# A change to a kernel

A Trainium2 kernel in Tile for eight cores. Each change is traced through the code before it is run; then its result is given, and at the end why.

## The inputs

From the reference program:

~~~python
kernel_name = 'mk_seq_preln_d1_jaxref_r4_1837bf'
_drawn_inputs = setup_float32
def setup_float32(seed: int=0):
    np.random.seed(seed)
    _w = jnp.asarray
    def _L0_attn_setup():
        import jax, jax.numpy as jnp
        import numpy as np
        MAX_WAVELENGTH = 10000.0
        NEG_INF = -1000000000.0
        def apply_rope(x):
            S, D = (x.shape[1], x.shape[-1])
            inv_freq = 1.0 / MAX_WAVELENGTH ** (jnp.arange(0, D, 2, dtype=jnp.float32) / D)
            t = jnp.arange(S, dtype=jnp.float32)[:, None] * inv_freq[None, :]
            emb = jnp.concatenate([t, t], axis=-1)
            cos = jnp.cos(emb)[None, :, None, :].astype(x.dtype)
            sin = jnp.sin(emb)[None, :, None, :].astype(x.dtype)
            x1, x2 = jnp.split(x, 2, axis=-1)
            rotated = jnp.concatenate([-x2, x1], axis=-1)
            return x * cos + rotated * sin
        key = jax.random.key(0)
        k1, k2, k3 = jax.random.split(key, 3)
        B, S, dim = (2, 512, 256)
        x = jax.random.normal(k1, (B, S, dim), dtype=jnp.float32)
        w_qkv = jax.random.normal(k2, (dim, 3 * dim), dtype=jnp.float32) * dim ** (-0.5)
        w_proj = jax.random.normal(k3, (dim, dim), dtype=jnp.float32) * dim ** (-0.5)
        b_proj = jnp.zeros((dim,), dtype=jnp.float32)
        return {'x': x, 'w_qkv': w_qkv, 'w_proj': w_proj, 'b_proj': b_proj}
    _L0_attn_in = _L0_attn_setup()
    def _L0_ffn_setup():
        import jax, jax.numpy as jnp
        import numpy as np
        INPUT_SIZE = 256
        OUTPUT_SIZE = 256
        key = jax.random.key(0)
        kx, kt, kp, ktn, kpn = jax.random.split(key, 5)
        x = jax.random.normal(kx, (8, 512, INPUT_SIZE), dtype=jnp.float32)
        theta = jax.random.normal(kt, (INPUT_SIZE, OUTPUT_SIZE), dtype=jnp.float32) * 0.02
        phi = jax.random.normal(kp, (INPUT_SIZE, OUTPUT_SIZE), dtype=jnp.float32) * 0.02
        theta_noise = jax.random.normal(ktn, (INPUT_SIZE, OUTPUT_SIZE), dtype=jnp.float32) * 0.01
        phi_noise = jax.random.normal(kpn, (INPUT_SIZE, OUTPUT_SIZE), dtype=jnp.float32) * 0.01
        return {'x': x, 'theta': theta, 'phi': phi, 'theta_noise': theta_noise, 'phi_noise': phi_noise}
    _L0_ffn_in = _L0_ffn_setup()
    _d = {'L0_attn_x': _L0_attn_in['x'], 'L0_attn_w_qkv': _L0_attn_in['w_qkv'], 'L0_attn_w_proj': _L0_attn_in['w_proj'], 'L0_attn_b_proj': _L0_attn_in['b_proj'], 'L0_ffn_theta': _L0_ffn_in['theta'], 'L0_ffn_phi': _L0_ffn_in['phi'], 'L0_ffn_theta_noise': _L0_ffn_in['theta_noise'], 'L0_ffn_phi_noise': _L0_ffn_in['phi_noise']}
    _x0 = _d['L0_attn_x']
    _d['L0_attn_x'] = jax.random.normal(jax.random.fold_in(jax.random.key(0), 1), (4, 2048, 256), dtype=_x0.dtype)
    del _x0
    return _d
def setup_float32(seed=0):
    import zlib
    import numpy as np
    out = dict(_drawn_inputs(seed))
    spreads = {'L0_attn_b_proj': (0.0, 0.1)}
    factors = {'L0_ffn_theta': 8.0, 'L0_ffn_theta_noise': 8.0}
    for name, (base, spread) in spreads.items():
        noise = np.random.default_rng([zlib.crc32(name.encode()), seed]).standard_normal(out[name].shape)
        drawn = base * np.exp(spread * noise) if base else spread * noise
        out[name] = jnp.asarray(drawn.astype(out[name].dtype))
    for name, factor in factors.items():
        out[name] = (out[name] * factor).astype(out[name].dtype)
    return out
def setup_inputs():
    return {k: jnp.asarray(v).astype(jnp.bfloat16) for k, v in setup_float32(0).items()}
~~~

## The kernel

This version passes the check below. Parts that the changes do not touch are left out, as marked.

~~~python
from contextlib import ExitStack
import numpy as np
import concourse.bass as bass
from concourse import mybir
from concourse.replica_groups import get_cc_xor_peer_info
FP32 = mybir.dt.float32
BF16 = mybir.dt.bfloat16
I32 = mybir.dt.int32
ACT = mybir.ActivationFunctionType
ALU = mybir.AluOpType
ENG = mybir.EngineType
S = 2048
D = 256
H = 16
HD = 16
NCH = 4
TWO_PI = 6.283185307179586
SUM_LO = 1e-20
SUM_HI = 1e20
def input_shard_spec():
    return {"L0_attn_x": (("core_a", "core_b"), None, None)}
def _tables():
    import ml_dtypes
    bf = ml_dtypes.bfloat16
    inv = 1.0 / 10000.0 ** (np.arange(0, HD, 2, dtype=np.float64) / HD)
    ang = np.arange(S, dtype=np.float64)[None, :] * np.concatenate([inv, inv])[:, None]
    ext = np.tile(np.concatenate([np.cos(ang), np.sin(ang)], 0), (4, 1)).astype(bf)
    own = np.stack([ext[:, p::2] for p in range(2)])
    k = np.arange(128)[:, None]
    j = np.arange(64)[None, :]
    mask = np.stack([2 * j + p >= k for p in range(2)]).astype(bf)
    qpos = 2 * np.arange(256).reshape(2, 128).T[:, :, None]
    mask2 = np.stack([np.arange(512)[None, None, :] <= qpos + p for p in range(2)]).astype(bf)
    eye16 = np.eye(16)
    ssum = np.kron(np.eye(4), np.block([[eye16, eye16], [eye16, eye16]]))
# ... lines 36 to 40 left out
def kernel(tc, ins, outs):
# ... lines 42 to 53 left out
    with (
        tc.sbuf_pool(name="const", bufs=1) as cst,
        tc.sbuf_pool(name="work", bufs=2) as wk,
        tc.sbuf_pool(name="pt", bufs=8) as ptp,
        tc.psum_pool(name="spool", bufs=3) as sps,
        tc.psum_pool(name="accp", bufs=1) as accps,
        tc.psum_pool(name="bgp", bufs=1) as bgps,
        ExitStack() as stack,
    ):
        stack.enter_context(tc.manual_schedule(engines={ENG.Activation, ENG.PE, ENG.DVE, ENG.Pool}))
        xs = [cst.tile([128, 4, D], BF16, name=f"xs{c}") for c in range(NCH)]
        rope = [cst.tile([128, 512], BF16, name=f"rope{c}") for c in range(NCH)]
        ropeq = [cst.tile([128, 256], BF16, name=f"ropeq{c}") for c in range(NCH)]
        early_sb = cst.tile([128, 260], BF16, name="early_sb")
        ident, ssum, sel = early_sb[:, 0:128], early_sb[:, 128:256], early_sb[:, 256:260]
        mask = cst.tile([128, 64], BF16, name="mask")
        mask2 = cst.tile([128, 2, 512], BF16, name="mask2")
        w_sb = cst.tile([128, 2, 3 * D], BF16, name="w_sb")
        wp_sb = cst.tile([128, 4, D], BF16, name="wp_sb")
        b_sb = cst.tile([1, D], BF16, name="b_sb")
        bb_sb = cst.tile([128, D], BF16, name="bb_sb")
        onec = cst.tile([128, 1], BF16, name="onec")
        nc.vector.memset(onec[:], 1.0)
        ones = cst.tile([1, 128], BF16, name="ones")
        nc.vector.memset(ones[:], 1.0)
        th = cst.tile([128, 4, 2, D], BF16, name="th")
        xown = cst.tile([128, 8, D], BF16, name="xown")
        zero = cst.tile([128, 512], BF16, name="zero")
        nc.vector.memset(zero[:], 0.0)
        mhalf = cst.tile([128, 4], FP32, name="mhalf")
# ... lines 84 to 86 left out
        def load_x(c, n=1):
            w = 4 // n
            for i in range(n):
                nc.sync.dma_start(
                    out=xs[c][:, i * w : i * w + w, :], in_=xv[:, 4 * c + i * w : 4 * c + i * w + w, :]
                )
        def load_rope(c):
            nc.sync.dma_start(out=rope[c][:], in_=rope_d[:, c * 512 : c * 512 + 512])
            nc.sync.dma_start(
                out=ropeq[c][:],
                in_=own_d[bass.ds(par, 1), :, c * 256 : c * 256 + 256].rearrange("q p n -> (q p) n"),
            )
        def load_x0(eng, i):
            eng.dma_start(out=xs[0][:, 2 * i : 2 * i + 2, :], in_=xv[:, 2 * i : 2 * i + 2, :])
# ... lines 101 to 104 left out
        nc.scalar.dma_start(out=early_sb[:], in_=early_d[:])
        for i, nm in enumerate(["L0_ffn_theta", "L0_ffn_theta_noise", "L0_ffn_phi", "L0_ffn_phi_noise"]):
            eng = nc.sync if i < 2 else nc.scalar
            eng.dma_start(out=th[:, i, :, :], in_=ins[nm].rearrange("(k p) n -> p k n", p=128))
        nc.scalar.dma_start(out=w_sb[:, :, 512:768], in_=wv3[:, :, 512:768])
# ... lines 110 to 113 left out
        nc.sync.dma_start(out=mask[:], in_=mask_d[bass.ds(par, 1), :, :].rearrange("q p n -> (q p) n"))
        for c in range(1, NCH):
            load_x(c)
            load_rope(c)
        nc.sync.dma_start(out=xown[:], in_=xo[bass.ds(par, 1), :, :, :].rearrange("q r t d -> (q r) t d"))
        nc.sync.dma_start(out=mask2[:], in_=mask2_d[bass.ds(par, 1), :, :, :].rearrange("q p t n -> (q p) t n"))
        warm = sps.tile([128, 2, 512], FP32, name="s")
        for i in range(8):
            nc.tensor.matmul(warm[:, i % 2, :], lhsT=zero[:, 0:128], rhs=zero[:], start=True, stop=True)
        wext = cst.tile([128, 2, 32, 32], BF16, name="wext")
        def expand_w():
            for kt in range(2):
                wv = w_sb[:, kt, 0:512].rearrange("p (h d) -> p h d", d=16)
                nc.vector.tensor_copy(wext[:, kt, :, 0:16], wv)
                nc.vector.tensor_copy(wext[:, kt, :, 24:32], wv[:, :, 0:8])
                nc.vector.tensor_scalar(wext[:, kt, :, 16:24], wv[:, :, 8:16], -1.0, None, ALU.mult)
        def wx(kind, kt, g):
            return wext[:, kt, 16 * kind + 4 * g : 16 * kind + 4 * g + 4, :].rearrange("p h d -> p (h d)")
        cs = cst.tile([128, 2, 2, D], BF16, name="cs")
        tf = [wk.tile([128, 512], FP32, name=f"tf{k}", bufs=1) for k in range(2)]
        tn = [wk.tile([128, 512], I32, name=f"tn{k}", bufs=1) for k in range(2)]
        half = wk.tile([128, 512], FP32, name="half", bufs=1)
        ang = {}
        def angle_sum():
            ang["ps"] = ps = sps.tile([128, 2, 512], FP32, name="s")
            for k in range(2):
                for j in range(2):
                    nc.tensor.matmul(
                        ps[:, k, :],
                        lhsT=ident,
                        rhs=th[:, 2 * k + j, :, :].rearrange("p a n -> p (a n)"),
                        start=j == 0,
                        stop=j == 1,
                    )
        def angle_round(k):
            nc.scalar.activation(tn[k][:], ang["ps"][:, k, :], ACT.Copy, scale=1.0 / TWO_PI)
        def angle_wrap(k):
            nc.vector.scalar_tensor_tensor(tf[k][:], tn[k][:], -TWO_PI, ang["ps"][:, k, :], ALU.mult, ALU.add)
        def angle_sin(k):
            if k == 0:
                nc.scalar.activation(half[:], tf[0][:], ACT.Sin, scale=0.5)
            else:
                nc.scalar.activation(cs[:, :, 1, :], tf[1][:].rearrange("p (a n) -> p a n", a=2), ACT.Sin)
        def angle_cos():
            h2 = half[:].rearrange("p (a n) -> p a n", a=2)
            nc.vector.scalar_tensor_tensor(cs[:, :, 0, :], h2, 2.0, h2, ALU.mult, ALU.mult)
        def load_late_weights():
            nc.gpsimd.memset(wp_sb[:], 0.0)
            for h in range(4):
                nc.gpsimd.dma_start(
                    out=wp_sb[32 * h : 32 * h + 16, :, :],
                    in_=wproj.rearrange("(g h d) n -> h d g n", g=4, h=4)[h],
                )
            nc.gpsimd.dma_start(out=b_sb[:], in_=bproj.rearrange("(o n) -> o n", o=1))
            nc.gpsimd.dma_start(out=bb_sb[:], in_=bproj.rearrange("(o n) -> o n", o=1).broadcast_to([128, D]))
        xnT = [cst.tile([128, 2, 512], BF16, name=f"xnT{c}") for c in range(NCH)]
        kx = [cst.tile([128, 4, 512], BF16, name=f"kx{c}") for c in range(NCH)]
        qx = [cst.tile([128, 4, 256], BF16, name=f"qx{c}") for c in range(NCH)]
        vx = [cst.tile([128, 4, H, 32], BF16, name=f"vx{c}") for c in range(NCH)]
        rbuf = cst.tile([128, 4, 8, 2, D], BF16, name="rbuf")
        def ln_stats(src, n, tag):
            st = wk.tile([128, n, 6], FP32, name=f"st{tag}")
            mv = wk.tile([128, n, 2], FP32, name=f"mv{tag}")
            for i in range(n):
                nc.vector.bn_stats(st[:, i, :], src(i))
            for i in range(n):
                nc.vector.bn_aggr(mv[:, i, :], st[:, i, :])
            rs = wk.tile([128, n], FP32, name=f"rs{tag}")
            nc.gpsimd.tensor_scalar(rs[:], mv[:, :, 1], 1e-5, None, ALU.add)
            nc.gpsimd.tensor_tensor(rs[:], rs[:], mhalf[:, 0:n], ALU.pow)
            return mv, rs
        def sbank(dt=FP32):
            return sps.tile([128, 2, 512] if dt == FP32 else [128, 2, 1024], dt, name="s")
        turn = [0]
        def bank(early, dt=FP32):
            turn[0] += 1
            if early and turn[0] % 2:
                return sbank(dt)[:, 0, :]
            return bgps.tile([128, 512] if dt == FP32 else [128, 1024], dt, name="bg")[:]
        def prep_tasks(c, early):
            xn = wk.tile([128, 4, D], BF16, name="xn")
            qe = wk.tile([128, 4, 256], BF16, name="qe")
            sv = {}
            def stats():
                sv["s"] = ln_stats(lambda i: xs[c][:, i, :], 4, "a")
            def apply():
                mv, rs = sv["s"]
                for i in range(4):
                    eng = nc.vector if c == 0 or (c == 1 and i < 2) else nc.gpsimd
                    eng.tensor_scalar(
                        xn[:, i, :], xs[c][:, i, :], mv[:, i, 0:1], rs[:, i : i + 1], ALU.subtract, ALU.mult
                    )
            def vinit():
                nc.gpsimd.memset(vx[c][:, :, :, 17:32], 0.0)
                nc.gpsimd.memset(vx[c][:, :, :, 16:17], 1.0)
            def tr():
                tp = bank(early, BF16).rearrange("p (a t n) -> p a t n", a=2, t=4)
                for dt in range(2):
                    for t in range(4):
                        nc.tensor.transpose(tp[:, dt, t, :], xn[:, t, dt * 128 : dt * 128 + 128], ident)
                flat = xnT[c][:].rearrange("p a n -> p (a n)")
                src = tp.rearrange("p a t n -> p (a t n)")
                (nc.scalar.copy if c == 1 else nc.vector.tensor_copy)(flat, src)
            def k_mm(g, dst=None):
                sv["k"] = kp = bank(early) if dst is None else dst
                for dt in range(2):
                    nc.tensor.matmul(kp, lhsT=wx(1, dt, g), rhs=xnT[c][:, dt, :], start=dt == 0, stop=dt == 1)
            def k_mul(g):
                nc.vector.tensor_mul(kx[c][:, g, :], sv["k"], rope[c][:])
            def k(g):
                k_mm(g)
                k_mul(g)
            def q1(gp):
                qp = bank(early)
                for j in range(2):
# ... lines 229 to 241 left out
            def q2(gp):
# ... lines 243 to 249 left out
                )
                dst = qx[c][:, 2 * gp : 2 * gp + 2, :].rearrange("p g n -> p (g n)")
                if (c, gp) in ((0, 1), (1, 0)):
                    nc.scalar.copy(dst, qs)
                else:
                    nc.vector.tensor_copy(dst, qs)
            def v_mm(tp, dst=None):
                sv["v"] = vp = bank(early) if dst is None else dst
                for t in range(2):
                    for dt in range(2):
                        nc.tensor.matmul(
                            vp[:, t * 256 : t * 256 + 256],
                            lhsT=xnT[c][:, dt, (2 * tp + t) * 128 : (2 * tp + t) * 128 + 128],
                            rhs=w_sb[:, dt, 512:768],
                            start=dt == 0,
                            stop=dt == 1,
                        )
            def v_copy(tp):
                nc.vector.tensor_copy(
                    vx[c][:, 2 * tp : 2 * tp + 2, :, 0:16], sv["v"].rearrange("p (b h d) -> p b h d", b=2, d=16)
                )
            def v(tp):
                v_mm(tp)
                v_copy(tp)
            return dict(stats=stats, apply=apply, vinit=vinit, tr=tr, k=k, k_mm=k_mm, k_mul=k_mul, q1=q1, q2=q2, v=v, v_mm=v_mm, v_copy=v_copy)
        ob = {}
        on = {}
        acc2 = accps.tile([128, 2, 256], FP32, name="acc")
        tok = [slice(t * 128, t * 128 + 128) for t in range(2)]
        def attn_steps(c, g):
            b = 4 * c
            steps = []
            last = c == NCH - 1 and g == 3
            if last:
                full = lambda t: [([(4 * j + i, 128 * t, 128 * t + 128, 128 * i) for i in range(4)], []) for j in range(c)]
                steps += [([(b, 0, 128, 0), (b + 1, 64, 128, 128)], [(0, 2)])] + full(0)
                steps += [
                    (
                        [(b, 128, 256, 0), (b + 1, 128, 256, 128), (b + 2, 128, 256, 256), (b + 3, 192, 256, 384)],
                        [(256, 2)],
                    )
                ] + full(1)
                ends = {c: 0, 2 * c + 1: 1}
                begins = (0, c + 1)
            else:
                for jp in range(2 * c):
                    steps.append(([(2 * jp, 0, 256, 0), (2 * jp + 1, 0, 256, 256)], []))
                steps.append(([(b, 0, 256, 0), (b + 1, 64, 256, 256), (b + 3, 192, 256, 448)], [(0, 4), (448, 1)]))
                steps.append(([(b + 2, 128, 256, 0)], [(0, 1)]))
                ends = {}
                begins = (0,)
            res = []
            if g == 0:
                ob[c] = wk.tile([128, 4, 256], BF16, name="ob")
            for n, (step, masks) in enumerate(steps):
                width = step[-1][3] + step[-1][2] - step[-1][1]
                pts = []
                def score(hp, step=step, width=width, pts=pts):
                    sp = sbank()
                    for kb, lo, hi, col in step:
                        for hh in range(2):
                            r0 = 32 * (2 * hp + hh)
                            nc.tensor.matmul(
                                sp[:, hh, col : col + hi - lo],
                                lhsT=kx[kb // 4][r0 : r0 + 32, g, (kb % 4) * 128 : (kb % 4) * 128 + 128],
                                rhs=qx[c][r0 : r0 + 32, g, lo:hi],
                                start=True,
                                stop=True,
                                tile_position=(r0, 0),
                            )
                    pt = ptp.tile([128, 2, 512], BF16, name="pt")
                    nc.scalar.activation(pt[:, :, 0:width], sp[:, :, 0:width], ACT.Exp, scale=0.25)
                    pts.append(pt)
                def maskit(masks=masks, pts=pts):
                    for pt in pts:
                        for col, k in masks:
                            if k == 1:
                                p = pt[:, :, col : col + 64]
                                m = mask[:].unsqueeze(1).broadcast_to([128, 2, 64])
                            else:
                                p = pt[:, :, col : col + 128 * k]
                                p = p.rearrange("p h (s n) -> p h s n", s=2)[:, :, :, 0:64]
                                m = mask[:].unsqueeze(1).unsqueeze(1).broadcast_to([128, 2, 2, 64])
                            nc.vector.tensor_tensor(p, p, m, ALU.mult)
                def value(n=n, step=step, pts=pts):
                    acc = acc2[:, g % 2, :]
                    order = [(i, h) for i in range(len(step)) for h in range(4)]
                    if last:
                        order.sort(key=lambda o: o[1] // 2)
                    for i, h in order:
                        kb, lo, hi, col = step[i]
                        nc.tensor.matmul(
                            acc[32 * h : 32 * h + 32, lo:hi],
                            lhsT=vx[kb // 4][:, kb % 4, 4 * g + h, :],
                            rhs=pts[h // 2][:, h % 2, col : col + hi - lo],
                            start=n in begins and i == 0,
                            stop=(n in ends or n == len(steps) - 1) and i == len(step) - 1,
                            tile_position=(0, 32 * h),
                            skip_group_check=True,
                        )
                    if n in ends:
                        sl = tok[ends[n]]
                        nc.vector.tensor_copy(ob[c][:, g, sl], acc[:, sl])
                    elif n == len(steps) - 1:
                        nc.vector.tensor_copy(ob[c][:, g, :], acc)
                res.append((score, maskit, value))
            return res
        okay = cst.tile([128, 2, 16], BF16, name="okay")
        nc.gpsimd.memset(okay[:], 1.0)
        def check_sums(rec):
            m, n = rec.shape[1:]
            ok = okay[:, 0:m, 0:n]
            for lim, op in ((1.0 / SUM_HI, ALU.is_ge), (1.0 / SUM_LO, ALU.is_le)):
                eq = wk.tile([128, 2, 16], BF16, name="eq")
                nc.gpsimd.tensor_scalar(eq[:, 0:m, 0:n], rec, lim, None, op)
                nc.gpsimd.tensor_tensor(ok, ok, eq[:, 0:m, 0:n], ALU.mult)
        flag = cst.tile([1, 16], I32, name="flag")
        nc.gpsimd.memset(flag[:], 0)
        flags = cst.tile([1, 8, 16], I32, name="flags")
        nc.gpsimd.memset(flags[:], 0)
        idle = cst.tile([1, 16], BF16, name="idle")
        idles = cst.tile([1, 8, 16], BF16, name="idles")
        nc.gpsimd.memset(idles[:], 0.0)
        anyflag = cst.tile([1, 1], I32, name="anyflag")
        us = {}
        def unsafe_min():
            us["red"] = red = wk.tile([128, 1], BF16, name="red")
            nc.vector.tensor_reduce(red[:], okay[:].rearrange("p t h -> p (t h)"), mybir.AxisListType.X, ALU.min)
        def unsafe_last(step, rec=None):
            if step == 0:
                us["rec"] = rec
                us["lim"] = lim = wk.tile([128, 1, 4], BF16, name="lim", bufs=1)
                nc.vector.tensor_scalar(lim[:], rec[:], 1.0 / SUM_HI, 1.0 / SUM_LO, ALU.max, ALU.min)
            elif step == 1:
                eq = wk.tile([128, 1, 4], BF16, name="eql", bufs=1)
                us["num"] = num = wk.tile([128, 1], FP32, name="num", bufs=1)
                nc.vector.scalar_tensor_tensor(
                    eq[:], us["lim"][:], 1.0, us["rec"][:], ALU.mult, ALU.is_equal, accum_out=num[:]
                )
            else:
                nc.vector.scalar_tensor_tensor(us["red"][:], us["num"][:], 3.5, us["red"][:], ALU.is_ge, ALU.mult)
        def unsafe_flag(cnt):
            nc.tensor.matmul(cnt, lhsT=us["red"][:], rhs=onec[:], start=True, stop=True)
            nc.scalar.activation(flag[:, 0:1], cnt, ACT.Copy, bias=128.0, scale=-1.0)
        def share_flag():
            cc = col["cc"]
            cc.remote_dma_broadcast_einops(flags[:], flag[:], remote_sem=cc.sems[-1], repeat="R p f -> S p R f")
        def any_flag():
            cc = col["cc"]
            cc.wait_inc(cc.sems[-1], 16, acquire=[flags[:]])
            nc.vector.tensor_reduce(anyflag[:], flags[:, :, 0], mybir.AxisListType.X, ALU.max)
        def redo(c, t):
            acc = wk.tile([128, 4, 128], BF16, name="redo_o", bufs=1)
            sc = wk.tile([128, 2048], FP32, name="redo_s", bufs=1)
            pr = wk.tile([128, 2048], BF16, name="redo_p", bufs=1)
            neg = wk.tile([128, 512], FP32, name="half", bufs=1)
            nk = 512 * c + 512
            nc.vector.tensor_scalar(neg[:], mask2[:, t, :], -1.0, 1e30, ALU.add, ALU.mult)
            for g in range(4):
                for h in range(4):
                    r0 = 32 * h
                    for j in range(c + 1):
                        sp = bank(False)
                        nc.tensor.matmul(
                            sp,
                            lhsT=qx[c][r0 : r0 + 32, g, t * 128 : t * 128 + 128],
                            rhs=kx[j][r0 : r0 + 32, g, :],
                            start=True,
                            stop=True,
                            tile_position=(r0, 0),
                        )
                        dst = sc[:, j * 512 : j * 512 + 512]
                        if j < c:
                            nc.vector.tensor_copy(dst, sp)
                        else:
                            nc.vector.tensor_mul(dst, sp, mask2[:, t, :])
                            nc.vector.tensor_add(dst, dst, neg[:])
                    mx = wk.tile([128, 1], FP32, name="redo_x")
                    nc.vector.tensor_reduce(mx[:], sc[:, 0:nk], mybir.AxisListType.X, ALU.max)
                    nc.vector.tensor_scalar(mx[:], mx[:], -0.25, None, ALU.mult)
                    ls = wk.tile([128, 1], FP32, name="redo_l")
                    nc.scalar.activation(
                        pr[:, 0:nk], sc[:, 0:nk], ACT.Exp, bias=mx[:, 0:1], scale=0.25, accum_out=ls[:]
                    )
                    nc.vector.reciprocal(ls[:], ls[:])
                    nc.vector.tensor_scalar(pr[:, 0:nk], pr[:, 0:nk], ls[:, 0:1], None, ALU.mult)
                    op = bank(False)
                    for j in range(c + 1):
                        tp = sbank(BF16)[:, 0, 0:512]
                        for b in range(4):
                            col = j * 512 + b * 128
                            nc.tensor.transpose(tp[:, b * 128 : b * 128 + 128], pr[:, col : col + 128], ident)
                        pT = wk.tile([128, 512], BF16, name="redo_t")
                        nc.vector.tensor_copy(pT[:], tp)
                        for b in range(4):
                            nc.tensor.matmul(
                                op[r0 : r0 + 32, 0:128],
                                lhsT=vx[j][:, b, 4 * g + h, :],
                                rhs=pT[:, b * 128 : b * 128 + 128],
                                start=j == 0 and b == 0,
                                stop=j == c and b == 3,
                                tile_position=(0, r0),
                            )
                    nc.vector.tensor_copy(acc[r0 : r0 + 32, g, :], op[r0 : r0 + 32, 0:128])
            again = finish(c, t, acc)
            for k in ("proj", "center", "flip", "ffn", "total", "root", "close"):
                again[k]()
        def fallback():
            val = nc.values_load(anyflag[0:1, 0:1], min_val=0, max_val=128)
            with tc.If(val != 0, preferred_fallthrough_block=False):
                cc = col["cc"]
                nc.gpsimd.memset(rbuf[0:1].rearrange("p b t q d -> p (b t q) d")[:, :, 0:1], 0.0)
                nc.gpsimd.tensor_copy(idle[:], rbuf[0:1, 0, 0, 0, 0:16])
                cc.remote_dma_broadcast_einops(idles[:], idle[:], remote_sem=cc.sems[5], repeat="R p f -> S p R f")
                cc.wait_inc(cc.sems[5], 16, acquire=[idles[:]], block_collective=True)
                nc.gpsimd.tensor_copy(rbuf[0:1, 0, :, 0, 0:1], idles[0:1, :, 0:1])
                for c in range(NCH):
                    for t in range(2):
                        redo(c, t)
                send(4, range(8), nc.gpsimd)
        def row_sums(dst, c, gs, ts=range(2)):
            for t in ts:
                for i, g in enumerate(gs):
                    nc.tensor.matmul(
                        dst[:, t, 4 * i : 4 * i + 4], lhsT=ob[c][:, g, tok[t]], rhs=sel, start=True, stop=True
                    )
        def spread_rec(dst, rec, i, t):
            for h in range(4):
                nc.tensor.matmul(
                    dst[32 * h : 32 * h + 32, :],
                    lhsT=rec[:, t, 4 * i + h : 4 * i + h + 1].broadcast_to([128, 32]),
                    rhs=ident,
                    start=True,
                    stop=True,
                    tile_position=(0, 32 * h),
                )
        def norm(c, gs):
            st = {}
            def n1():
                n = 4 * len(gs)
                lp = bank(False)[:, 0:32].rearrange("p (t h) -> p t h", t=2)
                row_sums(lp, c, gs)
                st["rec"] = rec = wk.tile([128, 2, 16], BF16, name="rec")
                with nc.allow_low_precision("bf16 like the probabilities"):
                    nc.vector.reciprocal(rec[:, :, 0:n], lp[:, :, 0:n])
                check_sums(rec[:, :, 0:n])
            def n2(gp):
                if gp[0] == 0:
                    on[c] = wk.tile([128, 4, 256], BF16, name="on")
                bp = bank(False)
                for i, g in enumerate(gp):
                    for t in range(2):
                        spread_rec(bp[:, i * 256 + t * 128 : i * 256 + t * 128 + 128], st["rec"], g, t)
                n = len(gp)
                nc.vector.tensor_mul(
                    on[c][:, gp[0] : gp[0] + n, :],
# ... lines 506 to 509 left out
        def finish(c, t, again=None):
            st = {}
            tt = 2 * c + t
            def proj(gs=range(4)):
                if gs[0] == 0:
                    st["pp"] = bank(False)[:, 0:256]
                    nc.tensor.matmul(st["pp"], lhsT=ones[:], rhs=b_sb[:], start=True, stop=False)
                for g in gs:
                    nc.tensor.matmul(
                        st["pp"],
                        lhsT=on[c][:, g, t * 128 : t * 128 + 128] if again is None else again[:, g, :],
                        rhs=wp_sb[:, g, :],
                        start=False,
                        stop=g == 3,
                    )
            def center():
                st["x1"] = x1 = wk.tile([128, D], FP32, name=f"x1{t}")
                nc.vector.tensor_add(x1[:], st["pp"], xown[:, tt, :])
                bs = wk.tile([128, 6], FP32, name=f"bs{t}")
                mv = wk.tile([128, 2], FP32, name=f"mw{t}")
                nc.vector.bn_stats(bs[:], x1[:])
                nc.vector.bn_aggr(mv[:], bs[:])
                st["xc"] = xc = wk.tile([128, D], BF16, name=f"xc{t}")
                nc.vector.tensor_scalar(xc[:], x1[:], mv[:, 0:1], None, ALU.subtract)
                st["rs"] = rs = wk.tile([128, 1], FP32, name=f"rt{t}")
                nc.gpsimd.tensor_scalar(rs[:], mv[:, 1:2], 1e-5, None, ALU.add)
                nc.gpsimd.tensor_tensor(rs[:], rs[:], mhalf[:, 0:1], ALU.pow)
            def flip():
                tp = bank(False, BF16)[:, 0:256]
                for dt in range(2):
                    nc.tensor.transpose(tp[:, dt * 128 : dt * 128 + 128], st["xc"][:, dt * 128 : dt * 128 + 128], ident)
                st["xT"] = wk.tile([128, 2, 128], BF16, name=f"xT{t}")
                nc.vector.tensor_copy(st["xT"][:].rearrange("p a n -> p (a n)"), tp)
            def ffn():
# ... lines 544 to 552 left out
                st["sq"] = sq = wk.tile([128, 512], FP32, name=f"sq{t}", bufs=1)
                f = wk.tile([128, 512], FP32, name="f", bufs=1)
                nc.vector.tensor_copy(f[:], fp)
                nc.gpsimd.tensor_tensor(sq[:], f[:], f[:], ALU.mult)
            def total():
                st["v"] = v = wk.tile([128, D], FP32, name=f"v{t}", bufs=1)
                nc.vector.scalar_tensor_tensor(
                    v[:], st["sq"][:, 0:256], 1e-30, st["sq"][:, 256:512], ALU.max, ALU.add
                )
            def root():
                v = st["v"]
                y = wk.tile([128, D], FP32, name=f"y{t}", bufs=1)
                w = wk.tile([128, D], FP32, name=f"yw{t}", bufs=1)
                yi = y[:].bitcast(I32)
                nc.vector.tensor_scalar(yi, v[:].bitcast(I32), 1, None, ALU.logical_shift_right)
                nc.vector.tensor_scalar(yi, yi, -1.0, float(0x5F3759DF), ALU.mult, ALU.add)
                st["y"], st["w"] = y, w
                if again is not None or (c, t) != (2, 1):
                    for _ in range(2):
                        nc.gpsimd.tensor_tensor(w[:], y[:], y[:], ALU.mult)
# ... lines 573 to 575 left out
                    nc.gpsimd.tensor_tensor(v[:], v[:], y[:], ALU.mult)
            def newton(last):
                v, y, w = st["v"], st["y"], st["w"]
                nc.vector.tensor_tensor(w[:], y[:], y[:], ALU.mult)
                nc.vector.scalar_tensor_tensor(w[:], w[:], -0.5, v[:], ALU.mult, ALU.mult)
                nc.vector.scalar_tensor_tensor(y[:], w[:], 1.5, y[:], ALU.add, ALU.mult)
                if last:
                    nc.vector.tensor_tensor(v[:], v[:], y[:], ALU.mult)
            def close():
                nc.vector.scalar_tensor_tensor(
                    rbuf[:, 0, tt, 0, :], st["v"][:], st["rs"][:, 0:1], st["x1"][:], ALU.mult, ALU.add
                )
            return dict(proj=proj, center=center, flip=flip, ffn=ffn, total=total, root=root, newton=newton, close=close)
        wpc = cst.tile([128, 4, D], BF16, name="wpc")
        xb = cst.tile([128, 2, D], FP32, name="xb")
        xcT = cst.tile([128, 2, 2, 128], BF16, name="xcT")
        def center_weights():
            ws = wk.tile([128, 4], FP32, name="ws", bufs=1)
            nc.vector.tensor_reduce(ws[:], wp_sb[:], mybir.AxisListType.X, ALU.add)
            nc.vector.tensor_scalar(ws[:], ws[:], 1.0 / D, None, ALU.mult)
            for g in range(4):
                nc.gpsimd.tensor_scalar(wpc[:, g, :], wp_sb[:, g, :], ws[:, g : g + 1], None, ALU.subtract)
        xcs = {}
        def add_own():
            for t in range(2):
                nc.gpsimd.tensor_tensor(xb[:, t, :], xown[:, 6 + t, :], bb_sb[:], ALU.add)
        def center_own():
            st = wk.tile([128, 2, 6], FP32, name="st_own", bufs=1)
            mv = wk.tile([128, 2, 2], FP32, name="mv_own", bufs=1)
            xcs["x"] = xc = wk.tile([128, 4, D], BF16, name="xn")
            for t in range(2):
                nc.vector.bn_stats(st[:, t, :], xb[:, t, :])
            for t in range(2):
                nc.vector.bn_aggr(mv[:, t, :], st[:, t, :])
                nc.gpsimd.tensor_scalar(xc[:, t, :], xb[:, t, :], mv[:, t, 0:1], None, ALU.subtract)
        def flip_own():
            tp = bank(False, BF16)[:, 0:512].rearrange("p (t a n) -> p t a n", t=2, a=2)
            for t in range(2):
                for dt in range(2):
                    nc.tensor.transpose(tp[:, t, dt, :], xcs["x"][:, t, dt * 128 : dt * 128 + 128], ident)
            nc.vector.tensor_copy(xcT[:], tp)
        class Tail:
            def __init__(self):
                self.st = [{}, {}]
                self.pT, self.var, self.fp, self.dir = ([None] * 2 for _ in range(4))
            def sums(self, t, dst):
                row_sums(dst, 3, [3], [t])
                self.st[t]["rec"] = rec = wk.tile([128, 1, 4], BF16, name=f"rec3{t}", bufs=1)
                with nc.allow_low_precision("bf16 like the probabilities"):
                    nc.vector.reciprocal(rec[:, 0, :], dst[:, t, :])
            def norm(self, t, dst):
                spread_rec(dst, self.st[t]["rec"], 0, 0)
                nc.vector.tensor_mul(on[3][:, 3, tok[t]], dst, ob[3][:, 3, tok[t]])
            def flipped(self, t, gs, dst=None):
                if gs[0] == 0:
                    dst = bank(False) if dst is None else dst
                    self.pT[t] = dst[:, 0:256].rearrange("p (a n) -> p a n", a=2)
                    self.var[t] = dst[:, 256:257]
# ... lines 634 to 643 left out
            def direct(self, t, gs):
                for g in gs:
                    nc.tensor.matmul(
                        self.dir[t],
                        lhsT=on[3][:, g, t * 128 : t * 128 + 128],
                        rhs=wp_sb[:, g, :],
                        start=g == 0,
                        stop=g == 3,
                        skip_group_check=True,
                    )
            def squares(self, t):
                self.st[t]["sqx"] = sqx = wk.tile([128, 2, 128], BF16, name="sqx")
                if t == 0:
                    nc.vector.tensor_mul(sqx[:], self.st[t]["xT"][:], self.st[t]["xT"][:])
                else:
                    nc.scalar.activation(sqx[:], self.st[t]["xT"][:], ACT.Square)
            def spread(self, t):
                var = self.var[t]
                for dt in range(2):
                    nc.tensor.matmul(
                        var, lhsT=self.st[t]["sqx"][:, dt, :], rhs=onec[:], start=dt == 0, stop=dt == 1
                    )
                self.st[t]["rs"] = rs = wk.tile([128, 1], FP32, name=f"rt{t}")
                nc.vector.tensor_scalar(rs[:], var, 1.0 / D, 1e-5, ALU.mult, ALU.add)
            def evac(self, t):
                self.st[t]["xT"] = xT = wk.tile([128, 2, 128], BF16, name=f"xT{t}")
                nc.vector.tensor_add(xT[:], self.pT[t], xcT[:, t])
            def ffn(self, t, dst=None):
                self.fp[t] = fp = [bank(False)] if dst is None else dst
                w = D // len(fp)
                for i, d in enumerate(fp):
                    for dt in range(2):
                        nc.tensor.matmul(
                            d[:, 0 : 2 * w].rearrange("p (a n) -> p a n", a=2),
                            lhsT=self.st[t]["xT"][:, dt, :],
                            rhs=cs[:, dt, :, i * w : i * w + w],
                            start=dt == 0,
                            stop=dt == 1,
                        )
            def square(self, t):
                self.st[t]["sq"] = []
                for i, d in enumerate(self.fp[t]):
                    n = 512 // len(self.fp[t])
                    sq = wk.tile([128, 512], FP32, name=("sq0", "sq1", "f")[t + i], bufs=1)
                    nc.scalar.activation(sq[:, 0:n], d[:, 0:n], ACT.Square)
                    self.st[t]["sq"].append(sq)
            def total(self, t):
                self.st[t]["v"] = []
                w = D // len(self.fp[t])
                for i, sq in enumerate(self.st[t]["sq"]):
                    v = wk.tile([128, D], FP32, name=("v0", "v1", "y1")[t + i], bufs=1)[:, 0:w]
                    nc.vector.scalar_tensor_tensor(v, sq[:, 0:w], 1e-30, sq[:, w : 2 * w], ALU.max, ALU.add)
                    self.st[t]["v"].append(v)
                    if i == 0:
                        nc.vector.reciprocal(self.st[t]["rs"][:], self.st[t]["rs"][:])
            def root(self, t):
                for v in self.st[t]["v"]:
                    nc.scalar.activation(v, v, ACT.Sqrt, scale=self.st[t]["rs"][:, 0:1])
            def close(self, t):
                w = D // len(self.fp[t])
                for i, v in enumerate(self.st[t]["v"]):
                    cols = slice(i * w, i * w + w)
                    nc.vector.tensor_tensor(rbuf[:, 0, 6 + t, 0, cols], v, self.st[t]["x1"][:, cols], ALU.add)
            def resid(self, t):
                self.st[t]["x1"] = x1 = wk.tile([128, D], FP32, name=f"x1{t}")
                nc.vector.tensor_add(x1[:], self.dir[t], xb[:, t, :])
        T = Tail()
        ov = out.rearrange("b (t r q) d -> r b t (q d)", q=2, r=128)
        col = {}
        def open_collective():
            col["cc"] = stack.enter_context(
                tc.collective(replica_groups=[list(range(8))], shared_outs=[rbuf[:], flags[:], idles[:]], sems=7)
            )
# ... lines 717 to 719 left out
        def send(i, ts, eng=nc.sync):
            cc = col["cc"]
            for arm in tc.SwitchCoreId([ENG.Pool, ENG.SP]):
                r = arm.logical % 8
                if r == 0:
                    if i == 0:
                        cc.wait_entry_barrier(synchronizes=[rbuf[:], flags[:], idles[:]])
                    cc.wait_inc(cc.sems[i], n_inc * len(ts), acquire=[rbuf[:, :, ts[0] : ts[-1] + 1]])
                    for t in ts:
                        eng.dma_start(
                            out=ov[:, :, t, :], in_=rbuf[:, :, t].rearrange("p b q d -> p b (q d)")
                        )
                else:
                    to = get_cc_xor_peer_info(arm.logical, r, node_id_4=arm.node_id_4)
                    for t in ts:
# ... lines 735 to 742 left out
        P = [prep_tasks(c, c < 2) for c in range(NCH)]
        F = [[finish(c, t) for t in range(2)] for c in range(NCH - 1)]
# ... lines 745 to 756 left out
        angle_sin(1)
        P[0]["q1"](0)
        kv = sbank()
        P[0]["k_mm"](0, kv[:, 0, :])
# ... lines 761 to 766 left out
        N = {c: norm(c, [0, 1, 2, 3]) for c in range(3)}
        N3 = norm(3, [0, 1, 2])
        def fin(c, key):
            for t in range(2):
                F[c][t][key]()
        def f1(c, t):
            F[c][t]["proj"]()
            F[c][t]["center"]()
        def last_sums():
            T.sums(0, bank(False)[:, 0:8].rearrange("p (t h) -> p t h", t=2))
            check_sums(T.st[0]["rec"][:])
        def run(f):
            if isinstance(f[0], dict):
                f[0][f[1]](*f[2:])
            else:
                f[0](*f[1:])
        def value_now(i):
            flow[i][0][2]()
        def tail_a():
            A = sbank()[:, 0, :]
            T.dir[0] = A[:, 0:256]
            T.var[0] = A[:, 511:512]
            T.spread(0)
        def last_norm():
            T.norm(0, bank(False)[:, 0:128])
        late = {
            (2, 16): [(fin, 0, "total"), (fin, 0, "root")],
            (3, 11): [(fin, 1, "total"), (fin, 1, "root")],
# ... lines 795 to 801 left out
        plan = {
            0: {
                0: [(P[0], "k", 1), (P[0], "v", 1)],
                1: [(P[1], "stats")],
                2: [(P[0], "q1", 1), (P[0], "k", 2)],
                3: [(P[0], "q2", 1), (P[1], "apply")],
                4: [(P[0], "k", 3), (P[2], "vinit"), (P[3], "vinit"), (load_late_weights,)],
                5: [(P[1], "tr")],
                6: [(P[1], "q1", 0), (P[1], "k", 0)],
                7: [(P[1], "q2", 0)],
            },
            1: {
                0: [(P[1], "v", 0)],
                1: [(P[1], "v", 1), (P[1], "q1", 1)],
                2: [(P[1], "k", 1)],
                3: [(P[1], "q2", 1)],
                4: [(P[1], "k", 2)],
                5: [(P[1], "k", 3)],
                6: [(P[2], "stats"), (P[2], "apply")],
                9: [(N[0][0],)],
                10: [(N[0][1], [0, 1])],
                11: [(N[0][1], [2, 3])],
                12: [(P[2], "tr"), (angle_cos,)],
                13: [(P[2], "q1", 0)],
                14: [(P[2], "k", 0)],
                15: [(P[2], "q2", 0)],
            },
            2: {
                0: [(P[2], "v", 0)],
                1: [(f1, 0, 0)],
                2: [(P[2], "v", 1)],
                3: [(f1, 0, 1)],
                4: [(P[2], "q1", 1)],
                5: [(F[0][0], "flip"), (center_weights,)],
                6: [(P[2], "k", 1)],
                7: [(P[2], "q2", 1)],
                8: [(F[0][1], "flip")],
                9: [(N[1][0],)],
                10: [(N[1][1], [0, 1])],
                11: [(N[1][1], [2, 3])],
                12: [(F[0][0], "ffn")],
                13: [(P[2], "k", 2), (P[3], "stats")],
                14: [(F[0][1], "ffn"), (P[3], "apply")],
                15: [(P[2], "k", 3)],
                17: [(f1, 1, 0)],
                19: [(P[3], "tr")],
                20: [(f1, 1, 1)],
                21: [(P[3], "q1", 0), (open_collective,)],
                22: [(P[3], "k", 0)],
                23: [(P[3], "q2", 0)],
            },
            3: {
                0: [(P[3], "v", 0), (add_own,)],
                1: [(F[1][0], "flip")],
                2: [(P[3], "v", 1)],
                3: [(F[1][1], "flip"), (center_own,)],
                4: [(P[3], "q1", 1)],
                5: [(F[1][0], "ffn")],
                6: [(P[3], "k", 1), (fin, 0, "close")],
                7: [(P[3], "q2", 1)],
                8: [(F[1][1], "ffn")],
                9: [(N[2][0],)],
                10: [(N[2][1], [0, 1])],
                11: [(N[2][1], [2, 3])],
                12: [(P[3], "k", 2)],
                16: [(flip_own,)],
                14: [(P[3], "k", 3)],
                17: [(f1, 2, 0)],
                18: [(f1, 2, 1)],
                19: [(F[2][0], "flip")],
                20: [(F[2][1], "flip")],
                23: [(fin, 1, "close"), (send, 0, range(4))],
                21: [(F[2][0], "ffn")],
                22: [(F[2][1], "ffn")],
                26: [(N3[0],)],
                27: [(N3[1], [0, 1])],
                28: [(N3[1], [2])],
                29: [(last_sums,), (fin, 2, "close"), (send, 1, range(4, 6))],
                30: [(T.flipped, 0, range(4)), (T.evac, 0), (T.squares, 0)],
            },
        }
        flow = []
        for c in range(NCH):
            i = 0
            for g in range(4):
                for step in attn_steps(c, g):
                    flow.append((step, plan[c].get(i, []), late.get((c, i), [])))
                    i += 1
        for i, (step, tasks, after) in enumerate(flow):
            step[0](0)
            step[0](1)
            for f in tasks:
                run(f)
            if i >= 1:
                flow[i - 1][0][1]()
            if i >= 2 and i - 2 != len(flow) - 5:
                flow[i - 2][0][2]()
            for f in after:
                run(f)
        unsafe_min()
        flow[-1][0][2]()
        T.square(0)
        nc.scalar.preload_act_table_set("sqrt_and_others")
        T.dir[1] = acc2[:, 0, :]
        B = sbank()[:, 0, :]
        C = sbank()[:, 0, :]
        T.flipped(1, [0], B)
        T.sums(1, C[:, 0:8].rearrange("p (t h) -> p t h", t=2))
        unsafe_last(0, T.st[1]["rec"])
        T.flipped(1, [1, 2])
        T.total(0)
        T.root(0)
# ... lines 914 to 938 left out
~~~

## The check

Each version is built for the chip and then run in the instruction-level simulator with its race detector on. The run must end, and the outputs must be finite and agree with the reference within bounds. A version can fail by a data race, a semaphore race, a deadlock, NaN or inf, wrong values, a read of memory that it has not written, or a refusal by the build. The simulator fills memory that was never written with NaN and refuses most reads of bytes that still belong to an earlier tile. Tile gives a tile its slot at its first write; tiles of one tag take their slots in the order in which the code first writes them, while other ready work may be reordered; a deadlock over slots is found when the kernel is built.

## Change 1, to the kernel above

~~~diff
--- before.py
+++ after.py
@@ -274,6 +274,7 @@
             return dict(stats=stats, apply=apply, vinit=vinit, tr=tr, k=k, k_mm=k_mm, k_mul=k_mul, q1=q1, q2=q2, v=v, v_mm=v_mm, v_copy=v_copy)
         ob = {}
         on = {}
+        shared = {}
         acc2 = accps.tile([128, 2, 256], FP32, name="acc")
         tok = [slice(t * 128, t * 128 + 128) for t in range(2)]
         def attn_steps(c, g):
@@ -295,7 +296,10 @@
                 for jp in range(2 * c):
                     steps.append(([(2 * jp, 0, 256, 0), (2 * jp + 1, 0, 256, 256)], []))
                 steps.append(([(b, 0, 256, 0), (b + 1, 64, 256, 256), (b + 3, 192, 256, 448)], [(0, 4), (448, 1)]))
-                steps.append(([(b + 2, 128, 256, 0)], [(0, 1)]))
+                if g % 2 == 0 and (c, g) != (NCH - 1, 2):
+                    steps.append(([(b + 2, 128, 256, 0), (b + 2, 128, 256, 128)], [(0, 2)]))
+                elif g % 2 == 0:
+                    steps.append(([(b + 2, 128, 256, 0)], [(0, 1)]))
                 ends = {}
                 begins = (0,)
             res = []
@@ -304,20 +308,24 @@
             for n, (step, masks) in enumerate(steps):
                 width = step[-1][3] + step[-1][2] - step[-1][1]
                 pts = []
-                def score(hp, step=step, width=width, pts=pts):
+                short = not last and step[0][0] == b + 2
+                if short:
+                    shared[c, g] = shared[c, g + 1] = pts
+                def score(hp, step=step, width=width, pts=pts, short=short):
                     sp = sbank()
                     for kb, lo, hi, col in step:
+                        gg = g + 1 if short and col else g
                         for hh in range(2):
                             r0 = 32 * (2 * hp + hh)
                             nc.tensor.matmul(
                                 sp[:, hh, col : col + hi - lo],
-                                lhsT=kx[kb // 4][r0 : r0 + 32, g, (kb % 4) * 128 : (kb % 4) * 128 + 128],
-                                rhs=qx[c][r0 : r0 + 32, g, lo:hi],
+                                lhsT=kx[kb // 4][r0 : r0 + 32, gg, (kb % 4) * 128 : (kb % 4) * 128 + 128],
+                                rhs=qx[c][r0 : r0 + 32, gg, lo:hi],
                                 start=True,
                                 stop=True,
                                 tile_position=(r0, 0),
                             )
-                    pt = ptp.tile([128, 2, 512], BF16, name="pt")
+                    pt = wk.tile([128, 2, 256], BF16, name="ptb", bufs=4) if short else ptp.tile([128, 2, 512], BF16, name="pt")
                     nc.scalar.activation(pt[:, :, 0:width], sp[:, :, 0:width], ACT.Exp, scale=0.25)
                     pts.append(pt)
                 def maskit(masks=masks, pts=pts):
@@ -331,17 +339,20 @@
                                 p = p.rearrange("p h (s n) -> p h s n", s=2)[:, :, :, 0:64]
                                 m = mask[:].unsqueeze(1).unsqueeze(1).broadcast_to([128, 2, 2, 64])
                             nc.vector.tensor_tensor(p, p, m, ALU.mult)
-                def value(n=n, step=step, pts=pts):
+                def value(n=n, step=step, pts=pts, short=short):
                     acc = acc2[:, g % 2, :]
+                    step = [(*p, pts) for p in step[: 1 if short else None]]
+                    if not last and g % 2 and n == len(steps) - 1:
+                        step.append((b + 2, 128, 256, 128, shared[c, g]))
                     order = [(i, h) for i in range(len(step)) for h in range(4)]
                     if last:
                         order.sort(key=lambda o: o[1] // 2)
                     for i, h in order:
-                        kb, lo, hi, col = step[i]
+                        kb, lo, hi, col, src = step[i]
                         nc.tensor.matmul(
                             acc[32 * h : 32 * h + 32, lo:hi],
                             lhsT=vx[kb // 4][:, kb % 4, 4 * g + h, :],
-                            rhs=pts[h // 2][:, h % 2, col : col + hi - lo],
+                            rhs=src[h // 2][:, h % 2, col : col + hi - lo],
                             start=n in begins and i == 0,
                             stop=(n in ends or n == len(steps) - 1) and i == len(step) - 1,
                             tile_position=(0, 32 * h),
@@ -882,11 +893,18 @@
         }
         flow = []
         for c in range(NCH):
-            i = 0
             for g in range(4):
-                for step in attn_steps(c, g):
-                    flow.append((step, plan[c].get(i, []), late.get((c, i), [])))
-                    i += 1
+                steps = attn_steps(c, g)
+                n = 2 * c + 2
+                for j, step in enumerate(steps):
+                    slots = [n * g + j] + ([n * g + j + 1] if j == len(steps) - 1 and len(steps) < n else [])
+                    flow.append(
+                        (
+                            step,
+                            [f for i in slots for f in plan[c].get(i, [])],
+                            [f for i in slots for f in late.get((c, i), [])],
+                        )
+                    )
         for i, (step, tasks, after) in enumerate(flow):
             step[0](0)
             step[0](1)
~~~

### Trace

1. The diff, hunk by hunk.
 - A new dict `shared`.
 - `attn_steps` for a non-last g: an even g, except (3, 2), gets a short step with two entries, (b+2, 128, 256, 0) and (b+2, 128, 256, 128). (3, 2) keeps one entry. An odd g gets no short step.
 - `score`: the entry with `col` nonzero uses `gg = g + 1` for the `kx` and `qx` indices. The short tile is `ptb`, [128, 2, 256] BF16, 4 buffers in `wk`.
 - `value`: each entry carries its source list, and the last step of an odd g appends (b+2, 128, 256, 128) from `shared`.
 - `flow`: slot numbers become `n * g + j`, and the last step of a shortened g also takes the following slot's tasks.

2. Which steps count as short? The test is `step[0][0] == b + 2`. Full steps begin at 2*jp < b and the diagonal at b, so only the new or old short step matches. For (3, 3), `last` excludes it. The flag is bound as a default argument in `score` and `value`. This closes.

3. Mask and widths. The two-entry step ends with col 128 and 128 columns, so width = 256. Its mask (0, 2) covers columns 0:256, viewed as s=2 of 128, the first 64 of each. That is the old (0, 1) mask applied per group. For (3, 2), width 128 and mask (0, 1). The tile has 256 columns, so both fit, and the exp fills every column that is read.

4. Accumulation flags. For c=0, g=1, the steps list has one entry, the diagonal, n=0. `value` extends it to four entries, and i=0 over 0:256 carries start. The stop condition `i == len(step) - 1` uses the extended list, so i=3. For an even g, `step[: 1 ...]` leaves one entry and the stop falls on i=0. Could the start of g+1 clear bits that g still needs, since the two halves of `acc2` share one bank? The value of g's short step precedes g+1's first value in `flow`. The Trainium skill on TensorE says that matmuls start and complete in program order, so g is closed first. This holds.

5. Do the `ptb` slots suffice? Each short step writes two tiles, so 4 buffers hold two short steps. For c=0: flow 0 is the g=0 diagonal, 1 its short, 2 the g=1 diagonal, 3 the g=2 diagonal, 4 the g=2 short, 5 the g=3 diagonal. The short tiles of flow 1 are last read by the value of flow 2, issued at i=4 after that step's scores. The scores at i=4 take the other two slots. In c=1, the short of g=0 is flow 9. It is the third allocation and reuses flow 1's slots, long since read. No cycle shows. Growth is 4 × 1024 bytes = 4 KiB per partition; the whole total cannot be formed with lines left out.

6. Slots. For c=1, n=4: g=0 takes 0..3, g=1 takes 4, 5 and then 6 with 7, g=2 takes 8..11, g=3 takes 12, 13 and then 14 with 15. For c=3, g=3, n=8 with eight steps gives 24..31. Every plan slot is visited once. The skipped value `len(flow) - 5` still falls on n=3 of the eight last steps. The flow length goes from 80 to 73; the arguments of `value_now` sit in left-out lines and are not judged.

7. The merged score now reads `kx[c][:, g + 1, 256:384]` and `qx[c][:, g + 1, 128:256]` one group earlier than before. Is each written by then? Scores run first in a trip: `step[0](0)`, `step[0](1)`, then `for f in tasks`. So, for the scores, a slot's tasks serve only later slots.
 - c=0, g=0: short at slot 1; `(P[0], "k", 1)` is at slot 0. Written.
 - c=0, g=2: short at slot 5; `(P[0], "k", 3)` at slot 4, and q2 of pair 1 at slot 3. Written.
 - c=1, g=0: short at slot 3; k 1 at slot 2. Written.
 - c=1, g=2: short at slot 11; k 3 at slot 5. Written.
 - c=3, g=0: short at slot 7; k 1 at slot 6. Written.

8. The remaining chunk is c=2, with n=6. g=0 has four full steps, the diagonal at slot 4 and the short at slot 5. The plan says `6: [(P[2], "k", 1)]`. In flow indices c=0 fills 0..5, c=1 fills 6..19, and c=2 starts at 20. The short step is flow 25, and k 1 runs among the tasks of flow 26. Does an earlier task write `kx[2][:, 1, :]`? The printed one is only `nc.vector.tensor_mul(kx[c][:, g, :], sv["k"], rope[c][:])` with g=1, called from that slot. Before it, plan[1] slot 14 calls k with g=0 only, which writes `kx[2][:, 0, :]`. In the old code g=1's first read of `kx[2]` group 1 was the diagonal at slot 10, after slot 6. So flow 25 with gg=1 loads `kx[2][r0 : r0 + 32, 1, 256:384]` before any write.

9. Could a dependency repair that? Tile draws dependencies from the traced order: the later `tensor_mul` becomes a write after the read, so it is made to wait for the matmul. The read therefore precedes the write on every schedule, and it is no race. `kx` lives in the `const` pool with one buffer, its own tile, so the bytes are fresh and hold the fill of NaN. The matmul would put NaN in `sp[:, :, 128:256]`, exp keeps it, and multiplying by the mask does not remove it.

10. The other reads at c=2. q pair 0 is done at plan[1] slot 15, covering groups 0 and 1. For g=2 the short is slot 17, k 3 is at slot 15 and q2 of pair 1 at slot 7. Only group 1 of chunk 2 is early.

11. Weighing. The flags, masks, slots of `ptb` and the flow indices close. The read at flow 25 is certain on every schedule: it reaches group 1 of `kx[2]` one trip before its first write. The forecast is a failure by a read of never-written memory, with the NaN in the scores as its consequence.

Verdict before the run: it reads memory that it has not written, or goes out of bounds (chance of passing: 4 in 100).

### Result

The version read memory that it had not written, or went out of bounds.

~~~text
concourse.bass_interp.WorkerFailure: Worker process crashed during simulation: 1 (exit code 1), 2 (exit code 1), 3 (exit code 1), 4 (exit code 1), 5 (exit code 1), 6 (exit code 1), 7 (exit code 1), 8 (exit code 1)
Worker 1 raised RuntimeError: Attempt to read data for sbuf tensor kx2_193 (id: 44) accessed memory that's uninitialized
(The other workers' errors are in this exception's `raised`, and on stderr.)
~~~

## Trying a fix

Step 8 found it: "sbuf tensor kx2_193" is `kx[2]`, group 1, read by the short step at slot 5 before `k` 1 at slot 6. A repair can write it by slot 4; trading places with `q1` 1 keeps both the merge and q2's order.

~~~diff
--- before.py
+++ after.py
@@ -843,7 +843,7 @@
                 2: [(P[2], "v", 1)],
                 3: [(f1, 0, 1)],
-                4: [(P[2], "q1", 1)],
+                4: [(P[2], "k", 1)],
                 5: [(F[0][0], "flip"), (center_weights,)],
-                6: [(P[2], "k", 1)],
+                6: [(P[2], "q1", 1)],
                 7: [(P[2], "q2", 1)],
                 8: [(F[0][1], "flip")],
~~~

The `kx[2]` group 1 product is then traced one trip before the short step's scores, and its inputs `xnT[2]`, `wext` and `rope[2]` are traced earlier still. `q1` 1 still precedes `q2` 1 at slot 7, whose result is first needed at slot 12. No tile is added. The other merged reads follow their writes. What remains is the left-out code, such as the argument of `value_now`, and the numerics behind the first fault. Chance of passing: 88 in 100.

The patched version passed the check.

The pass confirms that the reordered tasks build and give right values in the simulator; the patched version was not run on a chip. The patch cures the fault: it moves the write before the read and leaves the check alone. It gives up none of the merge; only the two trips between `q1` 1 and `q2` 1 are lost. No other printed slot shows the same slip.

## Why change 1 failed

The rule that decides is the simulator's refusal to read bytes never written; it comes from the message. Before the change, group 1's first own-chunk score stood at slot 10, after its write. By the code a chip would be harmed too: those scores would use whatever the SBUF held, and the results feed `value` for g=1. Not run on a chip.

The trace in hindsight. Step 8 decided it, and the run of the patched version bears it out. Step 5's "It is the third allocation" is loose: flow 9 is the third short step, and its tiles are the fifth and sixth allocations; the conclusion holds. Step 9's NaN path was not reached, since the simulator refused the read first. Step 6 left `value_now` open on left-out lines; the patched version passes with it as it stands.

To carry over. When a merged step reads a later group's operands early, compare, for every chunk, its slot with the slot of the task that writes that group, remembering that scores precede the tasks of the same trip.
